# A change to a kernel

A Trainium2 kernel in raw Bass. Each change is traced through the code before it is run; then its result is given, and at the end why.

## The inputs

The reference program's inputs, by name, type and shape:

~~~text
L0_attn_x: float32 [1, 2048, 128]
L0_attn_Wq: float32 [128, 128]
L0_attn_Wk: float32 [128, 128]
L0_attn_Wv: float32 [128, 128]
L0_attn_Wqkv: float32 [384, 128]
L0_attn_bqkv: float32 [384]
L0_attn_Wop: float32 [32, 128]
L0_attn_W2: float32 [1, 32]
L0_attn_b2: float32 [1]
L0_ffn_Wqkv: float32 [6, 128, 3072]
L0_ffn_q_scale: float32 [6, 64]
L0_ffn_k_scale: float32 [6, 64]
L0_ffn_Wo: float32 [6, 1024, 128]
L0_ffn_ln_g: float32 [6, 128]
L0_ffn_ln_b: float32 [6, 128]
L0_ffn_W1: float32 [6, 128, 682]
L0_ffn_b1: float32 [6, 682]
L0_ffn_W2: float32 [6, 341, 128]
L0_ffn_b2: float32 [6, 128]
~~~

## The kernel

This version passes the check below. Parts that the changes do not touch are left out, as marked.

~~~python
from contextlib import ExitStack
import concourse.bass as bass
from concourse import mybir
F32 = mybir.dt.float32
I32 = mybir.dt.int32
BF16 = mybir.dt.bfloat16
ALU = mybir.AluOpType
ACT = mybir.ActivationFunctionType
AX = mybir.AxisListType.X
P = 128
L = 2048
D = 128
HALF = D // 2
TILES = L // P
DEPTH = 6
HEADS = 16
DH = 64
PAIRS = HEADS // 2
INNER = HEADS * DH
WIN = 32
WINS = P // WIN
SLOTS = 2 * WIN
HID = int(D * 4 * 2 / 3)
HCH = (HID + P - 1) // P
CHUNK = [min(P, HID - c * P) for c in range(HCH)]
UNITS = DEPTH * TILES
DUOS = UNITS // 2
W2T = 2 * P
PAD = WIN
EPS = 1e-5
QK_SCALE = 8.0
NEG = -1e30
MAGIC = float(0x5F3759DF - (1 << 22) - (1 << 31))
FOLD_STEP = 9
LN_PARTS = ((0, 0, 16), (1, 0, 12), (1, 12, 16), (2, 0, 4), (2, 4, 8), (2, 8, 12), (2, 12, 16))
STEPS = UNITS + 7
GH = 4
GD = D // GH
LEARNED = 32
WINDOWS = (32.0, 64.0, 128.0, 256.0)
BIG = 1e18
class Step:
    def __init__(self, s, block):
        self.s, self.block = s, block
    def on(self, lag):
        return 0 <= self.s - lag < UNITS
    def unit(self, lag):
        return self.s - lag
    def tiles(self, u):
        return self.block * UNITS + min(max(u + 1, 0), UNITS)
    def duo_on(self, lag):
        return (self.s - lag) % 2 == 0 and 0 <= (self.s - lag) // 2 < DUOS
    def duo(self, lag):
        return (self.s - lag) // 2
    def duos(self, d):
        return self.block * DUOS + min(max(d + 1, 0), DUOS)
    def roots(self, s):
        full = self.block * (UNITS + 3)
        return full + (max(s + 1, 0) if s < UNITS else UNITS + min((s - UNITS) // 2 + 1, 3))
def folded_at(st):
    if st.block or not st.on(0):
        return None
    u = st.unit(0)
    if 1 <= u <= 4:
        return 0, u - 1
    layer, phase = u // TILES + 1, u % TILES - FOLD_STEP
    return (layer, phase) if layer < DEPTH and 0 <= phase < 4 else None
def shifts(block, u):
    return block * (UNITS // 3) + u // 3 + 1 if u >= 0 else 0
def duo_col(d):
    return PAD + d % (TILES // 2) * W2T
def duo_layer(d):
    return d // (TILES // 2)
def wait(eng, sem, value):
    if value > 0:
        eng.wait_ge(sem, value)
def steps(block, body):
    for s in range(STEPS):
        body(Step(s, block))
def build(nc, x, fWqkv, fqs, fks, fWo, fg, fb, fW1, fb1, fW2, fb2,
          aWqT, aWqkvT, abqkT, abv, aWopT, aW2T, ab2,
          c_rope, c_decay, c_mask, c_ident, c_dist, out):
    vo_scr = nc.dram_tensor("vo_scr", (DEPTH, P, HEADS * D), F32, kind="Internal").ap()
    w1_scr = nc.dram_tensor("w1_scr", (DEPTH, P, 2 * HID), F32, kind="Internal").ap()
    ctx = ExitStack()
    with ctx:
        def sb(name, shape, dt=F32):
            return ctx.enter_context(nc.sbuf_tensor(name, shape, dt))
        def sem(name):
            return ctx.enter_context(nc.semaphore(name))
        x_res = sb("x_res", [P, TILES, D])
        stream = sb("stream", [P, PAD + L + 2])
        spare = sb("spare", [P, P], BF16)
# ... lines 94 to 113 left out
        ARENA = 30400
        arena = sb("arena", [P, ARENA])
        used = [0]
        def carve(n):
            a = arena[:, used[0]:used[0] + n]
            used[0] += n
            assert used[0] <= ARENA, used[0]
            return a
# ... lines 122 to 131 left out
        prob_t = carve(INNER)
        g_t = [carve(HEADS * W2T).rearrange("p (h j t) -> p h j t", h=HEADS, j=2) for _ in range(2)]
        xn = carve(W2T)
        xn_t = carve(W2T)
        gelu = carve(HCH * W2T).rearrange("p (c t) -> p c t", c=HCH)
        hid = carve(HCH * W2T).rearrange("p (c t) -> p c t", c=HCH)
        small0 = used[0]
        junk = carve(2 * P)
# ... lines 140 to 146 left out
        small1 = used[0]
        table = [carve(4 * DH) for _ in range(3)]
        f_wv, f_wo, f_wvt = carve(INNER), carve(INNER), carve(INNER)
        used[0] = stage0
        ln_scratch = carve(TILES * D)
        mask_in = hid.rearrange("p c t -> p (c t)")[:, 0:4 * SLOTS].rearrange("p (e t k) -> p e t k", e=2, t=2)
        used[0] = 0
        g_q = carve(L)
        g_k = carve(L)
        g_v = carve(L).rearrange("p (t d) -> p t d", d=D)
        g_dist = carve(L)
        g_s = [[carve(L) for _ in range(2)] for _ in range(2)]
        g_pt = [carve(L) for _ in range(GH)]
        g_mask = [[carve(L) for _ in range(2)],
                  [w_vo[:, 1].rearrange("p h n -> p (h n)"), w_qk[:, 1, :]]]
        g_relu, g_in = g_pt[0], g_pt[1]
        g_xt, g_h = g_s[0][0], g_s[0][1][:, 0:512]
        g_w = carve(D + 3 * D + LEARNED + 1)
        g_w2 = carve(GH)
        g_bqk = carve(2)
        g_bv = carve(D)
        g_b2 = carve(1)
        g_thr = carve(TILES * GH).rearrange("p (t h) -> p t h", h=GH)
        g_dx = carve(TILES)
        g_mx = carve(2 * 2 * 4).rearrange("p (b e c) -> p b e c", b=2, e=2)
        g_nm = carve(2 * 2).rearrange("p (b e) -> p b e", b=2)
        g_sum = carve(GH * 2)
        g_rs = carve(GH * 2)
        g_ot = carve(P)
        G_UNITS = TILES * GH // 2
        g_chunks, g_groups = [], []
        for n in range(G_UNITS):
            keys = L - n // 2 * P
            widths = [min(512, keys - c) for c in range(0, keys, 512)]
            first = len(g_chunks) and g_chunks[-1][-1][0] + 1
            g_chunks.append([(first + c, c, w) for c, w in enumerate(widths)])
            first = len(g_groups) and g_groups[-1][-1][0] + 1
            g_groups.append([(first + e * len(widths) + c, e, c, w) for e in range(2) for c, w in enumerate(widths)])
        ln_between = arena[:, 2 * L:3 * L]
        def ln_tile(n, t):
            if n == 2:
                c0 = (3 - t // 4) * 512 + t % 4 * D
                return g_dist[:, c0:c0 + D]
            return (ln_scratch, ln_between)[n][:, t * D:(t + 1) * D]
        A = ctx.enter_context(nc.psum_tensor("ps_a", [P, 1024], F32))
        TT = ctx.enter_context(nc.psum_tensor("ps_t", [P, 1024], F32))
        T = [TT[:, n * 512:(n + 1) * 512] for n in range(2)]
        S = ctx.enter_context(nc.psum_tensor("ps_s", [P, 1024], F32))
        H = [ctx.enter_context(nc.psum_tensor(f"ps_h{n}", [P, 512], F32)) for n in range(2)]
        def s_bank(k, e):
            return (A, S)[k % 2][:, e * 512:e * 512 + 512]
        def t_bank(gidx):
            return (T[0], T[1], H[1][:])[gidx % 3]
        def start_bank(g):
            return (T[0], T[1], S[:, 0:512], S[:, 512:1024])[g]
        def post_banks(g):
            return ((T[0], T[1]), (A[:, 0:512], A[:, 512:1024]), (T[0], T[1]), (S[:, 0:512], S[:, 512:1024]))[g]
        def ln_bank(n, g):
            return (A[:, 0:512], A[:, 512:1024], T[0], T[1])[g] if n == 1 else start_bank(g)
        (const_in, gain_in, late_in, id_in, x_in, w0_in, w1_in, w_in, g_win, zero_done, misc_done, cast_done, out_done) = map(
            sem, "const_in gain_in late_in id_in x_in w0_in w1_in w_in g_win zero_done misc_done cast_done out_done".split())
        shifted = [sem(f"shifted{n}") for n in range(3)]
        spare_done = sem("spare_done")
        start_lo, start_hi = map(sem, "start_lo start_hi".split())
        (ln_stats, ln_mv, ln_rstd, ln_norm, ln_ps, ln_lo) = map(
            sem, "ln_stats ln_mv ln_rstd ln_norm ln_ps ln_lo".split())
        post_ps, post_add, stream_in = map(sem, "post_ps post_add stream_in".split())
        fold_in, wvt_ps, wvt_sb, vo_ps, vo_sb, bias_ps, bias_sb, w1g_done, fold_out0, fold_out1 = map(
# ... lines 215 to 232 left out
        g_tps, g_pt_sb, g_ops, g_otsb, g_ops2, g_rsd, g_upd = map(
            sem, "g_tps g_pt_sb g_ops g_otsb g_ops2 g_rsd g_upd".split())
        CONST_DMAS, GAIN_DMAS, LATE_DMAS = 6, 7, 15
        G_DMAS = 7 + GH
        def weights_in(block, layer):
            return 16 * 2 * layer if block == 0 else 16 * (2 * (DEPTH - 1) + 8 + 4 * max(layer - 1, 0))
        block = ctx.enter_context(nc.Block())
        @block.sync
        def _(sp):
            for t0 in range(0, TILES, 4):
                sp.dma_start(x_res[:, t0:t0 + 4, :],
                             x[0].rearrange("(t p) d -> p t d", p=P)[:, t0:t0 + 4, :]).then_inc(x_in, 16)
            def load_fold(layer):
                sp.dma_start(f_wv, fWqkv[layer][:, 2 * INNER:3 * INNER]).then_inc(fold_in, 16)
                sp.dma_start(f_wo.rearrange("p (c n) -> p c n", c=PAIRS),
                             fWo[layer].rearrange("(c p) n -> p c n", p=P)).then_inc(fold_in, 16)
            def load_w1(layer):
                sp.dma_start(w_1[:, layer % 2, :], fW1[layer]).then_inc(w1_in, 16)
            def load_w2(layer, landed):
                sp.dma_start(w_2[:, layer % 2, :].rearrange("p (c n) -> p c n", c=HCH), fW2[layer]).then_inc(landed, 16)
            def load_qk(layer):
                sp.dma_start(w_qk[:, layer % 2, :], fWqkv[layer][:, 0:2 * INNER]).then_inc(w_in, 16)
                load_w2(layer, w_in)
            def load_folded(layer):
                sp.dma_start(w_vo[:, layer % 2].rearrange("p h n -> p (h n)"), vo_scr[layer]).then_inc(w_in, 16)
                sp.dma_start(w_1[:, layer % 2, :], w1_scr[layer]).then_inc(w_in, 16)
            def load_gain(l0, l1, landed):
                gain = qk_gain[:].rearrange("p l (a h d) -> p l a h d", a=4, h=2)
                for a, src in ((0, fqs), (2, fks)):
                    row = src.rearrange("l (h d) -> l h d", h=2)
                    sp.dma_start(qk_gain[:, l0:l1, a * DH:(a + 1) * DH], src[l0:l1].partition_broadcast(P))\
                      .then_inc(landed, 16)
                    for h in range(2):
                        sp.dma_start(gain[:, l0:l1, a + 1, h, :], row[l0:l1, 1 - h, :].partition_broadcast(P))\
                          .then_inc(landed, 16)
            sp.dma_start(ident[:], c_ident).then_inc(id_in, 16)
# ... lines 269 to 280 left out
            for c in range(HCH):
                for e in range(2):
                    sp.dma_start(b1_in[0:CHUNK[c], :, c, e],
                                 fb1[:, e * HID + c * P:e * HID + c * P + CHUNK[c]].rearrange("l k -> k l"),
                                 allow_slow_non_contiguous=True)\
                      .then_inc(late_in, 16)
            load_w2(0, late_in)
            def shift_rows(st):
                u = st.unit(0)
                here, above = x_win[u % 3], x_win[(u - 1) % 3]
                sp.wait_ge(xw_sb, st.tiles(u))
                wait(sp, mean_ps, st.tiles(u - 3))
                sp.dma_start(here[WIN:P, 0, :], here[0:P - WIN, 1, :]).then_inc(shifted[u % 3], 16)
                sp.dma_start(here[0:WIN, 0, :], above[P - WIN:P, 1, :]).then_inc(shifted[u % 3], 16)
            def store_folded(layer):
                sp.wait_ge(vo_sb, 2 * layer + 2)
                sp.wait_ge(w1g_done, layer + 1)
                sp.dma_start(vo_scr[layer], w_vo[:, layer % 2].rearrange("p h n -> p (h n)"))\
                  .then_inc(fold_out[layer % 2], 16)
                sp.dma_start(w1_scr[layer], w_1[:, layer % 2, :]).then_inc(fold_out[layer % 2], 16)
# ... lines 301 to 322 left out
            def second_stack(st):
                if not st.on(0):
                    return
                u = st.unit(0)
                shift_rows(st)
                layer, t = u // TILES + 1, u % TILES
                if 2 <= layer < DEPTH and t == 8:
                    sp.wait_ge(y2_ps, DUOS + (layer - 1) * TILES // 2)
                    load_qk(layer)
                    load_folded(layer)
# ... lines 333 to 337 left out
            for dst, src in ((g_dist, c_dist), (g_w[:, 0:D], aWqT), (g_w[:, D:4 * D], aWqkvT),
                             (g_w[:, 4 * D:4 * D + LEARNED], aWopT),
                             *((g_w[g * LEARNED:(g + 1) * LEARNED, 4 * D + LEARNED:4 * D + LEARNED + 1], aW2T)
                               for g in range(GH)),
                             (g_bqk, abqkT), (g_bv, abv.partition_broadcast(P)), (g_b2, ab2.partition_broadcast(P))):
                sp.dma_start(dst, src).then_inc(g_win, 16)
# ... lines 344 to 349 left out
            for g in range(4):
                sp.wait_ge(post_add, 4 + g + 1)
                sp.dma_start(out[0].rearrange("(t p) d -> p t d", p=P)[:, 4 * g:4 * g + 4, :],
                             x_res[:, 4 * g:4 * g + 4, :]).then_inc(out_done, 16)
            sp.wait_ge(out_done, 4 * 16)
        @block.gpsimd
        def _(pool):
            pool.memset(half_pow[:], -0.5).then_inc(misc_done, 1)
            def layer_norm_rstd(part):
                n, t0, t1 = LN_PARTS[part]
                pool.wait_ge(ln_mv, part + 1)
                pool.tensor_scalar(rstd[:, t0:t1], mv[:, t0:t1, 1], EPS, None, ALU.add).then_inc(ln_rstd, 1)
                pool.wait_ge(ln_rstd, 2 * part + 1)
                pool.tensor_tensor(rstd[:, t0:t1], rstd[:, t0:t1], half_pow[:, t0:t1], ALU.pow).then_inc(ln_rstd, 1)
            def make_table(st, u):
                wait(pool, t1_k, st.tiles(u - 3))
                wait(pool, sw_k, st.tiles(u - 3))
                if st.block == 0 and u == 4:
                    pool.wait_ge(late_in, 16 * LATE_DMAS)
                pool.tensor_tensor(table[u % 3], rope[:, u % TILES, :], qk_gain[:, u // TILES, :], ALU.mult)\
                    .then_inc(table_ready, 1)
            def body(st):
                def swap_halves(u, n, raw_s, sw_s):
                    tab = table[u % 3][:, (2 * n + 1) * DH:(2 * n + 2) * DH]
                    pool.wait_ge(table_ready, st.tiles(u))
                    pool.wait_ge(raw_s, st.tiles(u))
                    pool.tensor_tensor(swapped.rearrange("p (c d) -> p c d", d=DH),
                                       raw[n].rearrange("p (c d) -> p c d", d=DH),
                                       tab.unsqueeze(1).to_broadcast([P, HEADS, DH]), ALU.mult).then_inc(sw_s, 1)
                def add_swapped(u, n, sw_s, t1_s, add_s):
                    r = rot[n][u % 2]
                    pool.wait_ge(sw_s, st.tiles(u))
                    pool.wait_ge(t1_s, st.tiles(u))
                    pool.tensor_tensor(r, r, swapped, ALU.add).then_inc(add_s, 1)
                def normalise(u, n, add_s, rot_s):
                    r = rot[n][u % 2].rearrange("p (h d) -> p h d", d=DH)
                    pool.wait_ge(add_s, st.tiles(u))
                    pool.wait_ge(root_done, st.roots(u))
                    pool.tensor_tensor(r, r, rn[u % 2][:, n * HEADS:(n + 1) * HEADS].unsqueeze(2)
                                       .to_broadcast([P, HEADS, DH]), ALU.mult).then_inc(rot_s, 1)
# ... lines 390 to 401 left out
            def zero_blocks():
                pool.memset(arena[:, 0:zeroed], 0.0).then_inc(zero_done, 1)
# ... lines 404 to 419 left out
        def _(dve):
            def layer_norm_stats(part):
                n, t0, t1 = LN_PARTS[part]
                for t in range(t0, t1):
                    last = dve.bn_stats(stats[:, t, :], x_res[:, t, :])
                last.then_inc(ln_stats, 1)
                dve.wait_ge(ln_stats, part + 1)
                for t in range(t0, t1):
                    last = dve.bn_aggr(mv[:, t, :], stats[:, t, :])
                last.then_inc(ln_mv, 1)
            def layer_norm(part):
                n, t0, t1 = LN_PARTS[part]
                dve.wait_ge(ln_rstd, 2 * part + 2)
                dve.wait_ge(ln_mv, part + 1)
                for t in range(t0, t1):
                    done = dve.tensor_scalar(ln_tile(n, t), x_res[:, t, :], mv[:, t, 0:1],
                                             rstd[:, t:t + 1], ALU.subtract, ALU.mult)
                    if t % 4 == 3:
                        done.then_inc(ln_norm, 1)
            def post(n, g):
                dve.wait_ge(post_ps, 4 * n + g + 1)
                for h, bank in enumerate(post_banks(g)):
                    dst = x_res[:, 4 * g:4 * g + 4, h * HALF:(h + 1) * HALF]
                    last = dve.scalar_tensor_tensor(dst, bank[:, 0:4 * HALF].rearrange("p (t d) -> p t d", t=4),
                                                    0.5, dst, ALU.mult, ALU.add)
                last.then_inc(post_add, 1)
            root_steps = [0]
            def roots(st):
                s = st.unit(1)
                a, b = (0 if st.on(1) else 2 * HEADS), (2 * HEADS + 2 if st.duo_on(7) else 2 * HEADS)
                half, t, r = (H[1][:, W2T + n * 64 + a:W2T + n * 64 + b] for n in range(3))
                y, u, dst = ny[:, a:b], nu[:, a:b], rn[s % 2][:, a:b]
                def chained(op):
                    op.then_inc(root_step, 1)
                    root_steps[0] += 1
                    dve.wait_ge(root_step, root_steps[0])
                if s % 2:
                    wait(dve, y1_ps, st.duos((s - 5) // 2))
                else:
                    wait(dve, mix_ps, st.duos((s - 4) // 2))
                if st.on(1):
                    dve.wait_ge(red_q, st.tiles(s))
                    dve.wait_ge(red_k, st.tiles(s))
                    wait(dve, rot_k, st.tiles(s - 2))
                    chained(dve.tensor_scalar(H[1][:, W2T:W2T + 2 * HEADS], ss[:, 0:2 * HEADS], 1e-24, 0.5, ALU.max, ALU.mult))
                if st.duo_on(7):
                    d = st.duo(7)
                    dve.wait_ge(var_done, st.duos(d))
                    wait(dve, xn_done, st.duos(d - 1))
                    chained(dve.tensor_scalar(H[1][:, W2T + 2 * HEADS:W2T + b], ss[:, 2 * HEADS:b], EPS, 0.5, ALU.add, ALU.mult))
                chained(dve.tensor_scalar(y.bitcast(I32), half.bitcast(I32), -0.5, MAGIC, ALU.mult, ALU.add))
                chained(dve.tensor_tensor(t, half, y, ALU.mult))
# ... lines 472 to 478 left out
            def body(st):
                s3 = S[:].rearrange("p (h k) -> p h k", k=SLOTS)
                def first_part(u, n, raw_s, turned, t1_s):
                    tab = table[u % 3][:, 2 * n * DH:(2 * n + 1) * DH]
                    dve.wait_ge(raw_s, st.tiles(u))
                    dve.wait_ge(table_ready, st.tiles(u))
                    wait(dve, turned, 2 * st.tiles(u - 2))
                    dve.tensor_tensor(rot[n][u % 2].rearrange("p (h d) -> p h d", d=DH),
                                      A[:].rearrange("p (h d) -> p h d", d=DH),
                                      tab.unsqueeze(1).to_broadcast([P, HEADS, DH]), ALU.mult).then_inc(t1_s, 1)
                def sums(u, n, sq_s, red_s):
                    dve.wait_ge(sq_s, st.tiles(u))
                    dve.tensor_reduce(ss[:, n * HEADS:(n + 1) * HEADS], square[n].rearrange("p (h d) -> p h d", d=DH),
                                      AX, ALU.add).then_inc(red_s, 1)
                def hidden(d, c):
                    k = CHUNK[c]
                    dve.wait_ge(gelu_done, HCH * st.duos(d - 1) + c + 1)
                    wait(dve, y2_ps, st.duos(d - 1))
                    dve.scalar_tensor_tensor(hid[0:k, c, :], H[0][0:k, 0:W2T], b1[0:k, duo_layer(d), c, 0:1],
                                             gelu[0:k, c, :], ALU.add, ALU.mult).then_inc(hid_done, 1)
                u, even = st.unit(0), st.s % 2 == 0
# ... lines 500 to 510 left out
                if even and st.duo_on(6):
                    d = st.duo(6)
                    c0 = duo_col(d)
                    dve.wait_ge(y1_ps, st.duos(d))
                    lo, hi = stream[0:HALF, c0:c0 + W2T], stream[HALF:P, c0 + 1:c0 + 1 + W2T]
                    dve.tensor_tensor(lo, H[1][0:HALF, 0:W2T], lo, ALU.add)
                    dve.tensor_tensor(hi, H[1][HALF:P, 0:W2T], hi, ALU.add).then_inc(res1, 1)
                if st.on(2):
                    dve.wait_ge(max_done, st.tiles(v))
# ... lines 520 to 547 left out
                if st.s == UNITS + 6:
                    post(st.block, 2)
                    if st.block == 0:
                        dve.wait_ge(post_add, 3)
                        layer_norm_stats(1)
                if folded_at(st) and folded_at(st)[1] == 3:
                    fold_gain(folded_at(st)[0])
                if even and st.duo_on(8):
                    d = st.duo(8)
                    c0, b = duo_col(d), duo_layer(d)
                    dve.wait_ge(y2_ps, st.duos(d))
                    lo, hi = stream[0:HALF, c0:c0 + W2T], stream[HALF:P, c0 + 1:c0 + 1 + W2T]
                    dve.scalar_tensor_tensor(lo, H[0][0:HALF, W2T:2 * W2T], b2_col[0:HALF, b:b + 1], lo,
                                             ALU.add, ALU.add)
                    dve.scalar_tensor_tensor(hi, H[0][HALF:P, W2T:2 * W2T], b2_col[HALF:P, b:b + 1], hi,
                                             ALU.add, ALU.add).then_inc(res2, 1)
            def start(n, blk):
                for g in range(4):
                    c0 = PAD + g * 512
                    dve.wait_ge(ln_ps, 4 * n + g + 1)
                    dve.tensor_copy(stream[HALF:P, c0 + 1:c0 + 513], start_bank(g)[HALF:P, :]).then_inc(start_hi, 1)
            def fold_bias(layer):
                if layer == 0:
                    dve.wait_ge(late_in, 16 * LATE_DMAS)
                dve.wait_ge(bias_ps, layer + 1)
                hb = TT[:, 0:HCH * 2].rearrange("p (c e) -> p c e", c=HCH)
                dve.tensor_tensor(b1[:, layer, 0:2, :], hb[:, 0:2, :], b1_in[:, layer, 0:2, :], ALU.add)
                dve.tensor_tensor(b1[0:CHUNK[2], layer, 2, :], hb[0:CHUNK[2], 2, :], b1_in[0:CHUNK[2], layer, 2, :],
                                  ALU.add).then_inc(bias_sb, 1)
            def fold_gain(layer):
                dve.wait_ge(bias_ps, layer + 1)
                dve.tensor_scalar(w_1[:, layer % 2, :], w_1[:, layer % 2, :], ln_g[:, layer:layer + 1], None,
                                  ALU.mult).then_inc(w1g_done, 1)
# ... lines 581 to 583 left out
            dve.wait_ge(x_in, 64)
            layer_norm_stats(0)
            layer_norm(0)
            start(0, 0)
            dve.wait_ge(id_in, 16)
# ... lines 589 to 594 left out
            dve.wait_ge(post_add, 4)
            layer_norm_stats(2)
            dve.wait_ge(sw_k, UNITS)
            dve.wait_ge(sq_k, UNITS)
            layer_norm(1)
            layer_norm(2)
            dve.wait_ge(g_win, 16 * G_DMAS)
            dve.tensor_reduce(g_w2, ident[:].rearrange("p (g k) -> p g k", g=GH), AX, ALU.add).then_inc(g_w2_done, 1)
            dve.wait_ge(g_w2_done, 1)
            dve.tensor_scalar(g_w2, g_w2, g_w[:, 4 * D + LEARNED:4 * D + LEARNED + 1], None, ALU.mult)\
               .then_inc(g_w2_done, 1)
            def keys_and_values(g):
                cols = slice(g * 512, (g + 1) * 512)
                dve.wait_ge(g_k_ps, g + 1)
                dve.tensor_scalar(g_k[:, cols], (S[:, 512:1024], T[1])[g % 2], g_bqk[:, 1:2], None, ALU.add)\
                   .then_inc(g_k_sb, 1)
            def values(g):
                dve.wait_ge(g_v_ps, g + 1)
                dve.tensor_tensor(g_v[:, 4 * g:4 * g + 4, :],
                                  A[:, g % 2 * 512:g % 2 * 512 + 512].rearrange("p (t d) -> p t d", d=D),
                                  g_bv.unsqueeze(1).to_broadcast([P, 4, D]), ALU.add).then_inc(g_v_sb, 1)
            for g in range(4):
                dve.wait_ge(g_qin_sb, g + 1)
                dve.tensor_scalar(g_relu[:, g * 512:(g + 1) * 512], g_in[:, g * 512:(g + 1) * 512], 0.0, None, ALU.max)\
                   .then_inc(g_relu_sb, 1)
            for g in range(2):
                keys_and_values(g)
            dve.wait_ge(g_zps, 1)
            dve.tensor_scalar(g_dx.rearrange("p (g k) -> p g k", g=GH),
                              H[0][:, 0:TILES].rearrange("p (k g) -> p g k", g=GH), g_b2, None, ALU.add)\
               .then_inc(g_zc, 1)
            keys_and_values(2)
            dve.wait_ge(g_zc, 2)
            dve.tensor_scalar(g_dx, g_dx, 1.0, None, ALU.add).then_inc(g_zc, 1)
            dve.wait_ge(g_zc, 3)
            dve.reciprocal(g_dx, g_dx).then_inc(g_zc, 1)
            dve.wait_ge(g_zc, 4)
            for h in range(GH):
                last = dve.tensor_scalar(g_thr[:, :, h], g_dx, float(L), WINDOWS[h], ALU.mult, ALU.add)
            last.then_inc(g_thr_done, 1)
            dve.wait_ge(g_thr_done, 1)
            keys_and_values(3)
            def update(t):
                dve.wait_ge(g_ops2, t + 1)
                b = t % 2
                dve.reciprocal(g_rs[:, GH * b:GH * b + GH], g_sum[:, GH * b:GH * b + GH]).then_inc(g_rsd, 1)
                dve.wait_ge(g_rsd, t + 1)
                for h in range(GH):
                    c = slice(h * GD, (h + 1) * GD)
                    last = dve.scalar_tensor_tensor(x_res[:, t, c], H[0][:, W2T + h * GD:W2T + (h + 1) * GD],
                                                    g_rs[:, GH * b + h:GH * b + h + 1], x_res[:, t, c],
                                                    ALU.mult, ALU.add)
                last.then_inc(g_upd, 1)
                if t % 4 == 1 and t > 4:
                    layer_norm(2 + t // 4)
                if t % 4 == 3:
                    dve.wait_ge(g_upd, t + 1)
                    layer_norm_stats(3 + t // 4)
            def mask_rows(n, e):
                t, keys = n // 2, L - n // 2 * P
                h = n % 2 * 2 + e
                dve.tensor_scalar(g_mask[n % 2][e][:, 0:keys], g_dist[:, 0:keys], g_thr[:, t, h:h + 1], -BIG,
                                  ALU.is_gt, ALU.mult).then_inc(g_msk, 1)
            def masked_scores(n):
                b = n % 2
                last = len(g_chunks[n]) - 1
                dve.wait_ge(g_msk, 2 * n + 2)
                if n >= 2:
                    dve.wait_ge(g_tps, g_groups[n - 2][-1][0] + 1)
                for k, c, w in g_chunks[n]:
                    for e in range(2):
                        cols = slice(c * 512, c * 512 + w)
                        dve.wait_ge(g_sps, 2 * k + e + 1)
                        dve.tensor_tensor_reduce(g_s[b][e][:, cols], s_bank(k, e)[:, 0:w], g_mask[b][e][:, cols],
                                                 2.0 / float(L) ** 0.5, -3.0e38, ALU.add, ALU.max,
                                                 g_mx[:, b, e, c:c + 1]).then_inc(g_smx, 1)
                    if n + 1 < G_UNITS and 1 <= c < last:
                        mask_rows(n + 1, c - 1)
                    if c == 0 and last > 0 and n >= 4 and n % 2 == 0:
                        update((n - 4) // 2)
                dve.wait_ge(g_smx, 2 * g_chunks[n][-1][0] + 2)
                dve.tensor_reduce(g_nm[:, b, :], g_mx[:, b, :, 0:len(g_chunks[n])], AX, ALU.max, negate=True)\
                   .then_inc(g_nmx, 1)
                if last == 0 and n % 2 == 0:
                    update((n - 4) // 2)
                if n + 1 < G_UNITS:
                    for e in range(max(last - 1, 0), 2):
                        mask_rows(n + 1, e)
            mask_rows(0, 0)
            mask_rows(0, 1)
            for g in range(4):
                values(g)
            dve.wait_ge(y2_ps, DUOS)
            dve.wait_ge(fold_out[1], 32 * DEPTH // 2)
            for n in range(G_UNITS + 4):
                if n < G_UNITS:
                    masked_scores(n)
                elif n % 2 == 0:
                    update((n - 4) // 2)
            layer_norm(6)
            start(2, 1)
            steps(1, body)
            post(1, 3)
        @block.scalar
        def _(act):
            def body(st):
                def hidden(d, c):
                    k = CHUNK[c]
                    act.wait_ge(h_ps, HCH * st.duos(d - 1) + c + 1)
                    wait(act, hid_done, HCH * st.duos(d - 1))
                    act.activation(gelu[0:k, c, :], H[0][0:k, W2T:2 * W2T], ACT.Gelu,
                                   bias=b1[0:k, duo_layer(d), c, 1:2]).then_inc(gelu_done, 1)
                def keep_raw(u, n, proj_s, sw_s, sq_s, raw_s):
                    act.wait_ge(proj_s, st.tiles(u))
                    wait(act, sw_s, st.tiles(u - 1))
                    wait(act, sq_s, st.tiles(u - 1))
                    dst = raw[n].rearrange("p (c h d) -> p c h d", h=2, d=DH // 2)
                    src = A[:].rearrange("p (c h d) -> p c h d", h=2, d=DH // 2)
                    for h in range(2):
                        last = act.activation(dst[:, :, h, :], src[:, :, 1 - h, :], ACT.Copy)
                    last.then_inc(raw_s, 1)
                def squared(u, n, raw_s, red_s, sq_s):
                    wait(act, red_s, st.tiles(u - 1))
                    act.wait_ge(raw_s, st.tiles(u))
                    act.activation(square[n], raw[n], ACT.Square).then_inc(sq_s, 1)
                def queries(v, n):
                    act.wait_ge(qt_ps, 2 * st.tiles(v) - 1 + n)
                    wait(act, scores_ps, st.tiles(v - 1))
                    act.activation(q_t[:, n * 512:(n + 1) * 512], T[n], ACT.Copy).then_inc(qt_sb, 1)
                u, even = st.unit(0), st.s % 2 == 0
                if not even and st.duo_on(7):
                    d = st.duo(7)
# ... lines 727 to 744 left out
                if not even and st.duo_on(7):
                    d = st.duo(7)
                    act.wait_ge(xnt_ps, st.duos(d))
                    wait(act, h_ps, HCH * st.duos(d - 1))
                    act.activation(xn_t, H[0][:, 0:W2T], ACT.Copy).then_inc(xnt_sb, 1)
                if st.on(1):
                    queries(u - 1, 0)
# ... lines 752 to 812 left out
            def start(n, blk):
                for g in range(4):
                    c0 = PAD + g * 512
                    act.wait_ge(ln_ps, 4 * n + g + 1)
                    act.activation(stream[0:HALF, c0:c0 + 512], start_bank(g)[0:HALF, :], ACT.Copy).then_inc(start_lo, 1)
            start(0, 0)
            steps(0, body)
            def turned(g):
                act.wait_ge(ln_ps, 4 + g + 1)
                act.activation(g_xt[:, g * 512:(g + 1) * 512], ln_bank(1, g), ACT.Copy).then_inc(ln_lo, 1)
            def query_input(g):
                act.wait_ge(g_qin, g + 1)
                act.activation(g_in[:, g * 512:(g + 1) * 512], A[:, g % 2 * 512:g % 2 * 512 + 512], ACT.Copy)\
                   .then_inc(g_qin_sb, 1)
# ... lines 827 to 834 left out
            def queries(g):
                act.wait_ge(g_q_ps, g + 1)
                act.activation(g_q[:, g * 512:(g + 1) * 512], (S[:, 0:512], T[0])[g % 2], ACT.Identity,
                               bias=g_bqk[:, 0:1]).then_inc(g_q_sb, 1)
            queries(0)
            queries(1)
            act.wait_ge(g_hps, 1)
            act.activation(g_h, H[1][:], ACT.Copy).then_inc(g_hsb, 1)
            queries(2)
            act.wait_ge(g_zc, 1)
            act.activation(g_dx, g_dx, ACT.Exp, scale=-1.0).then_inc(g_zc, 1)
            queries(3)
            for n in range(G_UNITS + 2):
                if n >= 3 and n % 2 == 1:
                    t = (n - 3) // 2
                    act.wait_ge(g_ops, t + 1)
                    wait(act, g_ops2, t)
                    act.activation(g_ot, H[0][:, 0:P], ACT.Copy).then_inc(g_otsb, 1)
                if 1 <= n <= G_UNITS:
                    t, pair = (n - 1) // 2, (n - 1) % 2
                    wait(act, g_ops, t)
                    for gidx, e, c, w in g_groups[n - 1]:
                        act.wait_ge(g_tps, gidx + 1)
                        act.activation(g_pt[2 * pair + e][:, c * 512:c * 512 + w], t_bank(gidx)[:, 0:w], ACT.Copy)\
                           .then_inc(g_pt_sb, 1)
                if n < G_UNITS:
                    t = n // 2
                    act.wait_ge(g_nmx, n + 1)
                    if t >= 2:
                        act.wait_ge(g_rsd, t - 1)
                    for e in range(2):
                        h = n % 2 * 2 + e
                        row = g_s[n % 2][e][:, 0:L - t * P]
                        act.activation(row, row, ACT.Exp, bias=g_nm[:, n % 2, e:e + 1],
                                       accum_out=g_sum[:, GH * (t % 2) + h:GH * (t % 2) + h + 1]).then_inc(g_exp, 1)
            start(2, 1)
            steps(1, body)
        @block.tensor
        def _(pe):
            def ln_transposes(n, g):
                pe.wait_ge(ln_norm, 4 * n + g + 1)
                for k in range(4):
                    last = pe.transpose(ln_bank(n, g)[:, k * P:(k + 1) * P], ln_tile(n, 4 * g + k), ident[:])
                last.then_inc(ln_ps, 1)
            def turn_over(bank, n):
                for _ in range(n):
                    pe.matmul(bank, spare[:], spare[:].unsqueeze(1).to_broadcast([P, 4, P]), start=True, stop=True)
            def post(n, g):
                pe.wait_ge(res2, n * DUOS + DUOS - TILES // 2 + 2 * g + 2)
                if g == 0:
                    pe.wait_ge(mean_t, (n + 1) * UNITS)
                elif g == 1:
                    pe.wait_ge(mean_a, (n + 1) * UNITS)
                elif g == 2:
                    pe.wait_ge(post_add, 4 * n + 1)
                for k in range(4):
                    c0 = PAD + (4 * g + k) * P
                    lo, hi = post_banks(g)
                    pe.transpose(lo[:, k * HALF:(k + 1) * HALF], stream[0:HALF, c0:c0 + P], ident[0:HALF, 0:HALF])
                    last = pe.transpose(hi[:, k * HALF:(k + 1) * HALF], stream[HALF:P, c0 + 1:c0 + P + 1],
                                        ident[HALF:P, HALF:P])
                last.then_inc(post_ps, 1)
            def fold(layer, phase):
                par = layer % 2
                if phase == 0:
                    pe.wait_ge(fold_in, 32 * (layer + 1))
                    for c in range(PAIRS):
                        last = pe.transpose(TT[:, c * P:(c + 1) * P], f_wv[:, c * P:(c + 1) * P], ident[:])
                    last.then_inc(wvt_ps, 1)
                elif phase < 3:
                    pe.wait_ge(wvt_sb, layer + 1)
                    for c in range(4 * phase - 4, 4 * phase):
                        for e in range(2):
                            r = slice(e * DH, (e + 1) * DH)
                            col = e * 512 + c % 4 * D
                            last = pe.matmul(TT[:, col:col + D], f_wvt[r, c * P:(c + 1) * P],
                                             f_wo[r, c * D:(c + 1) * D], start=True, stop=True)
                    last.then_inc(vo_ps, 1)
                else:
                    pe.wait_ge(w1_in, 16 * (layer + 1))
                    if layer == 0:
                        pe.wait_ge(const_in, 16 * CONST_DMAS)
                    for c in range(HCH):
                        for e in range(2):
                            off = e * HID + c * P
                            last = pe.matmul(TT[0:CHUNK[c], c * 2 + e:c * 2 + e + 1], w_1[:, par, off:off + CHUNK[c]],
                                             ln_b[:, layer:layer + 1], start=True, stop=True)
                    last.then_inc(bias_ps, 1)
            def fold_read(layer, phase):
                if phase == 0:
                    pe.wait_ge(wvt_sb, layer + 1)
                elif phase < 3:
                    pe.wait_ge(vo_sb, 2 * layer + phase)
                else:
                    pe.wait_ge(bias_sb, layer + 1)
            def body(st):
                def transposes(src, s):
                    for n in range(2):
                        for c in range(4 * n, 4 * n + 4):
                            last = pe.transpose(T[n][:, c % 4 * P:(c % 4 + 1) * P], src[:, c * P:(c + 1) * P], ident[:])
                        last.then_inc(s, 1)
                def project(u, part, sem_out):
                    c0 = PAD + u % TILES * P
                    for n in range(2):
                        off = part * INNER + n * 512
                        last = pe.matmul(A[:, n * 512:(n + 1) * 512], stream[:, c0:c0 + P],
                                         w_qk[:, u // TILES % 2, off:off + 512], start=True, stop=True)
                    last.then_inc(sem_out, 1)
                def means(v):
                    src = prob_t.rearrange("p (h k t) -> p k h t", h=HEADS, k=2)
                    for k in range(2):
                        for w in range(WINS):
                            r = slice(w * WIN, (w + 1) * WIN)
                            dst = (A, TT)[w // 2][:, w % 2 * 512:(w % 2 + 1) * 512]
                            last = pe.matmul(dst, x_win[v % 3][r, k, :], src[r, k], start=(k == 0), stop=(k == 1))
                    last.then_inc(mean_ps, 1)
                def mixed(d, heads):
                    for h in heads:
                        last = pe.matmul(H[1][:, 0:W2T], w_vo[:, duo_layer(d) % 2, h, :],
                                         g_t[d % 2][:, h].rearrange("p j t -> p (j t)"),
                                         start=(h == 0), stop=(h == HEADS - 1))
                    return last
                def hidden(d, c):
                    k = CHUNK[c]
                    if c:
                        pe.wait_ge(hid_done, HCH * st.duos(d - 1) + c)
                    for e in range(2):
                        off = e * HID + c * P
                        last = pe.matmul(H[0][0:k, e * W2T:(e + 1) * W2T], w_1[:, duo_layer(d) % 2, off:off + k],
                                         xn_t, start=True, stop=True)
                    last.then_inc(h_ps, 1)
                u, even = st.unit(0), st.s % 2 == 0
                folded = folded_at(st)
                if st.on(0):
                    if u % TILES == 0:
                        if st.block == 0 and u == 0:
                            pe.wait_ge(w0_in, 16)
                            pe.wait_ge(stream_in, 1)
                        else:
                            pe.wait_ge(w_in, weights_in(st.block, u // TILES))
                    if u >= TILES:
# ... lines 976 to 992 left out
                if drained and not even:
                    turn_over(S[:, 0:512], 4 if st.s == UNITS + 3 else 12)
                if not even and st.s > UNITS and st.duo_on(5):
                    d = st.duo(5)
# ... lines 997 to 1033 left out
                if even and st.duo_on(6):
# ... lines 1035 to 1037 left out
                    for j in range(2):
                        c0 = duo_col(d) + j * P
                        last = pe.matmul(H[0][:, j * P:(j + 1) * P], stream[:, c0:c0 + P], center[:],
                                         start=True, stop=True)
                    last.then_inc(cen_ps, 1)
                if not even and st.duo_on(7):
# ... lines 1044 to 1057 left out
                if even and st.duo_on(8):
# ... lines 1059 to 1063 left out
                    for c in range(HCH):
                        last = pe.matmul(H[0][:, W2T:2 * W2T], w_2[0:CHUNK[c], duo_layer(d) % 2, c * D:(c + 1) * D],
                                         hid[0:CHUNK[c], c, :], start=(c == 0), stop=(c == HCH - 1))
                    last.then_inc(y2_ps, 1)
# ... lines 1068 to 1093 left out
                if st.on(1):
# ... lines 1095 to 1099 left out
                    for e in range(2):
                        for w in range(WINS):
                            g = (w + e) % WINS
                            pe.matmul(S[w * WIN:(w + 1) * WIN, e * 512:(e + 1) * 512],
                                      ident_b[g * WIN:(g + 1) * WIN, g * WIN:(g + 1) * WIN],
                                      mask[g * WIN:(g + 1) * WIN, e, min(v % TILES, 1):min(v % TILES, 1) + 1, :]
                                      .to_broadcast([WIN, 8, SLOTS]), start=True, stop=True, skip_group_check=True)
                    wait(pe, halo, st.tiles(v - 1))
                    for n in range(2):
                        pe.wait_ge(kt_sb, 2 * st.tiles(v) - 1 + n)
                        for c in range(4 * n, 4 * n + 4):
                            for w in range(WINS):
                                for e in range(2):
                                    r = slice(e * DH, (e + 1) * DH)
                                    col = e * 512 + c * SLOTS
                                    last = pe.matmul(S[w * WIN:(w + 1) * WIN, col:col + SLOTS],
                                                     q_t[r, c * P + w * WIN:c * P + (w + 1) * WIN],
                                                     k_t[v % 2][r, c, w * WIN:w * WIN + SLOTS],
                                                     start=False, stop=True, skip_group_check=True)
                    last.then_inc(scores_ps, 1)
            pe.wait_ge(id_in, 16)
# ... lines 1121 to 1127 left out
            for g in range(3):
                if g < 2:
                    pe.wait_ge(post_add, 2)
                else:
                    pe.wait_ge(post_add, 3)
                ln_transposes(1, g)
            pe.wait_ge(g_win, 16 * G_DMAS)
            for g in range(4):
# ... lines 1136 to 1139 left out
                pe.matmul(A[:, (g % 2) * 512:(g % 2) * 512 + 512], g_w[:, 0:D], g_xt[:, g * 512:(g + 1) * 512],
                          start=True, stop=True).then_inc(g_qin, 1)
            def queries_keys(g):
                cols = slice(g * 512, (g + 1) * 512)
                pe.wait_ge(g_qin_sb, g + 1)
                wait(pe, g_q_sb, g - 1)
                pe.matmul((S[:, 0:512], T[0])[g % 2], g_w[:, D:2 * D], g_in[:, cols], start=True, stop=True)\
                  .then_inc(g_q_ps, 1)
                wait(pe, g_k_sb, g - 1)
                pe.matmul((S[:, 512:1024], T[1])[g % 2], g_w[:, 2 * D:3 * D], g_in[:, cols], start=True, stop=True)\
                  .then_inc(g_k_ps, 1)
            def values(g):
                wait(pe, g_qin_sb, 4)
                wait(pe, g_v_sb, g - 1)
                for k in range(4):
                    t = 4 * g + k
                    last = pe.matmul(A[:, g % 2 * 512 + k * D:g % 2 * 512 + (k + 1) * D], g_in[:, t * P:(t + 1) * P],
                                     g_w[:, 3 * D:4 * D], start=True, stop=True)
                last.then_inc(g_v_ps, 1)
            queries_keys(0)
            queries_keys(1)
            pe.wait_ge(g_relu_sb, 4)
            for g in range(4):
                last = pe.matmul(H[1][g * LEARNED:(g + 1) * LEARNED, :], g_w[:, 4 * D:4 * D + LEARNED],
                                 g_relu[:, g * 512:(g + 1) * 512], start=True, stop=True)
            last.then_inc(g_hps, 1)
            queries_keys(2)
            pe.wait_ge(g_hsb, 1)
            pe.wait_ge(g_w2_done, 2)
            for k in range(4):
                last = pe.matmul(H[0][:, k * GH:(k + 1) * GH], g_h[:, k * P:(k + 1) * P], g_w2, start=True, stop=True)
            last.then_inc(g_zps, 1)
            queries_keys(3)
            for g in range(4):
                if g == 2:
                    turn_over(H[1][:], 8)
                values(g)
            turn_over(H[1][:], 6)
            pe.wait_ge(g_q_sb, 4)
            pe.wait_ge(g_k_sb, 4)
            pe.wait_ge(g_v_sb, 4)
            def scores(n, chunk):
                k, c, w = chunk
                t = n // 2
                wait(pe, g_smx, 2 * (k - 1))
                for e in range(2):
                    h = n % 2 * 2 + e
                    r = slice(h * GD, (h + 1) * GD)
                    pe.matmul(s_bank(k, e)[:, 0:w], g_q[r, t * P:(t + 1) * P],
                              g_k[r, t * P + c * 512:t * P + c * 512 + w], start=True, stop=True).then_inc(g_sps, 1)
            def transpose_group(n, group):
                gidx, e, c, w = group
                pe.wait_ge(g_exp, 2 * n + e + 1)
                wait(pe, g_pt_sb, gidx - 2)
                for k in range(w // P):
                    last = pe.transpose(t_bank(gidx)[:, k * P:(k + 1) * P],
                                        g_s[n % 2][e][:, c * 512 + k * P:c * 512 + (k + 1) * P], ident[:])
                last.then_inc(g_tps, 1)
            def attend(t):
                pe.wait_ge(g_pt_sb, g_groups[2 * t + 1][-1][0] + 1)
                pe.wait_ge(g_zc, 1)
                wait(pe, g_upd, t)
                for k in range(TILES - t):
                    for h in range(GH):
                        c = slice(h * GD, (h + 1) * GD)
                        last = pe.matmul(H[0][c, 0:P], g_v[:, t + k, c], g_pt[h][:, k * P:(k + 1) * P],
                                         start=(k == 0), stop=(k == TILES - t - 1), skip_group_check=True)
                last.then_inc(g_ops, 1)
            stream_of_chunks = [(n, chunk) for n in range(G_UNITS) for chunk in g_chunks[n]]
            issued = 0
            for n in range(G_UNITS + 4):
                groups = g_groups[n - 1] if 1 <= n <= G_UNITS else []
                here = g_chunks[min(n, G_UNITS - 1)][-1][0] + 1
                ahead = min(g_chunks[n - 1][-1][0] + 3 if n else 2, len(stream_of_chunks)) if n < G_UNITS else issued
                while issued < ahead:
                    scores(*stream_of_chunks[issued])
                    issued += 1
                if n >= 3 and n % 2 == 1 and (n - 3) // 2 < TILES:
                    attend((n - 3) // 2)
                if n >= 4 and n % 2 == 0:
                    t = (n - 4) // 2
                    pe.wait_ge(g_otsb, t + 1)
                    wait(pe, g_upd, t)
                    pe.transpose(H[0][:, W2T:W2T + P], g_ot, ident[:]).then_inc(g_ops2, 1)
                for i in range(0, len(groups), 2):
                    for group in groups[i:i + 2]:
                        transpose_group(n - 1, group)
                    if issued < here:
                        scores(*stream_of_chunks[issued])
                        issued += 1
                while issued < here:
                    scores(*stream_of_chunks[issued])
                    issued += 1
            pe.wait_ge(g_pt_sb, g_groups[-1][-1][0] + 1)
            pe.wait_ge(g_smx, 2 * g_chunks[-1][-1][0] + 2)
            for g in range(4):
                ln_transposes(2, g)
            pe.wait_ge(zero_done, 2)
            steps(1, body)
            post(1, 3)
def constants():
# ... lines 1241 to 1252 left out
    decay = np.tile(base ** (P // (WIN // 2)), 4).astype(np.float32)[:, None]
# ... lines 1254 to 1261 left out
def kernel(**inputs):
# ... lines 1263 to 1279 left out
    args = {k: nc.dram_tensor(k, v.shape, mybir.dt.from_np(v.dtype), kind="ExternalInput").ap()
            for k, v in arrays.items()}
    out = nc.dram_tensor("out", (1, L, D), F32, kind="ExternalOutput").ap()
# ... lines 1283 to 1286 left out
~~~

## The check

Each version is built for the chip and then run in the instruction-level simulator with its race detector on. The run must end, and the outputs must be finite and agree with the reference within bounds. A version can fail by a data race, a semaphore race, a deadlock, NaN or inf, wrong values, a read of memory that it has not written, or a refusal by the build. The simulator fills memory that was never written with NaN and refuses most reads of bytes that still belong to an earlier tile. The race detector takes semaphore waits and drains, with what follows from them, as order. Queue order serves between TensorE's matmuls and transposes, except in the row-tile case below; on another engine it does not order a compute instruction's write after an earlier compute instruction's read, whatever the distance. It also counts as data races, when nothing orders them, two engines on one PSUM bank and 32-partition quadrant, reads included; two matmuls from different row tiles of one tiling mode into one bank and quadrant; and two Pool instructions in which different Q7 cores both read or both write the same 16 partitions, the cores being counted from each operand's start partition. A wait on an engine's compute instruction covers its earlier compute instructions. Most reads of SBUF or PSUM bytes last written under another tensor's name are refused, padding included.

## Change 1, to the kernel above

~~~diff
--- before.py
+++ after.py
@@ -32,7 +32,8 @@
 NEG = -1e30
 MAGIC = float(0x5F3759DF - (1 << 22) - (1 << 31))
 FOLD_STEP = 9
-LN_PARTS = ((0, 0, 16), (1, 0, 12), (1, 12, 16), (2, 0, 4), (2, 4, 8), (2, 8, 12), (2, 12, 16))
+LN_PARTS = ((0, 0, 16), (1, 0, 12), (1, 12, 16), (2, 0, 4), (2, 12, 16), (2, 4, 8), (2, 8, 12))
+G_ORDER = [t for k in range(TILES // 2) for t in (k, TILES - 1 - k)]
 STEPS = UNITS + 7
 GH = 4
 GD = D // GH
@@ -176,7 +177,7 @@
         G_UNITS = TILES * GH // 2
         g_chunks, g_groups = [], []
         for n in range(G_UNITS):
-            keys = L - n // 2 * P
+            keys = L - G_ORDER[n // 2] * P
             widths = [min(512, keys - c) for c in range(0, keys, 512)]
             first = len(g_chunks) and g_chunks[-1][-1][0] + 1
             g_chunks.append([(first + c, c, w) for c, w in enumerate(widths)])
@@ -636,23 +637,24 @@
             keys_and_values(3)
             def update(t):
                 dve.wait_ge(g_ops2, t + 1)
-                b = t % 2
+                b, tile = t % 2, G_ORDER[t]
                 dve.reciprocal(g_rs[:, GH * b:GH * b + GH], g_sum[:, GH * b:GH * b + GH]).then_inc(g_rsd, 1)
                 dve.wait_ge(g_rsd, t + 1)
                 for h in range(GH):
                     c = slice(h * GD, (h + 1) * GD)
-                    last = dve.scalar_tensor_tensor(x_res[:, t, c], H[0][:, W2T + h * GD:W2T + (h + 1) * GD],
-                                                    g_rs[:, GH * b + h:GH * b + h + 1], x_res[:, t, c],
+                    last = dve.scalar_tensor_tensor(x_res[:, tile, c], H[0][:, W2T + h * GD:W2T + (h + 1) * GD],
+                                                    g_rs[:, GH * b + h:GH * b + h + 1], x_res[:, tile, c],
                                                     ALU.mult, ALU.add)
                 last.then_inc(g_upd, 1)
-                if t % 4 == 1 and t > 4:
-                    layer_norm(2 + t // 4)
-                if t % 4 == 3:
+                if t in (6, 7, 14, 15):
                     dve.wait_ge(g_upd, t + 1)
-                    layer_norm_stats(3 + t // 4)
+                    layer_norm_stats(3 + (6, 7, 14, 15).index(t))
+                if t == 14:
+                    layer_norm(3)
+                    layer_norm(4)
             def mask_rows(n, e):
-                t, keys = n // 2, L - n // 2 * P
-                h = n % 2 * 2 + e
+                t = G_ORDER[n // 2]
+                keys, h = L - t * P, n % 2 * 2 + e
                 dve.tensor_scalar(g_mask[n % 2][e][:, 0:keys], g_dist[:, 0:keys], g_thr[:, t, h:h + 1], -BIG,
                                   ALU.is_gt, ALU.mult).then_inc(g_msk, 1)
             def masked_scores(n):
@@ -675,7 +677,7 @@
                 dve.wait_ge(g_smx, 2 * g_chunks[n][-1][0] + 2)
                 dve.tensor_reduce(g_nm[:, b, :], g_mx[:, b, :, 0:len(g_chunks[n])], AX, ALU.max, negate=True)\
                    .then_inc(g_nmx, 1)
-                if last == 0 and n % 2 == 0:
+                if last == 0 and n >= 4 and n % 2 == 0:
                     update((n - 4) // 2)
                 if n + 1 < G_UNITS:
                     for e in range(max(last - 1, 0), 2):
@@ -691,6 +693,7 @@
                     masked_scores(n)
                 elif n % 2 == 0:
                     update((n - 4) // 2)
+            layer_norm(5)
             layer_norm(6)
             start(2, 1)
             steps(1, body)
@@ -864,7 +867,7 @@
                         act.wait_ge(g_rsd, t - 1)
                     for e in range(2):
                         h = n % 2 * 2 + e
-                        row = g_s[n % 2][e][:, 0:L - t * P]
+                        row = g_s[n % 2][e][:, 0:L - G_ORDER[t] * P]
                         act.activation(row, row, ACT.Exp, bias=g_nm[:, n % 2, e:e + 1],
                                        accum_out=g_sum[:, GH * (t % 2) + h:GH * (t % 2) + h + 1]).then_inc(g_exp, 1)
             start(2, 1)
@@ -872,7 +875,7 @@
         @block.tensor
         def _(pe):
             def ln_transposes(n, g):
-                pe.wait_ge(ln_norm, 4 * n + g + 1)
+                pe.wait_ge(ln_norm, 4 * n + ((1, 3, 4, 4)[g] if n == 2 else g + 1))
                 for k in range(4):
                     last = pe.transpose(ln_bank(n, g)[:, k * P:(k + 1) * P], ln_tile(n, 4 * g + k), ident[:])
                 last.then_inc(ln_ps, 1)
@@ -1180,7 +1183,7 @@
             pe.wait_ge(g_v_sb, 4)
             def scores(n, chunk):
                 k, c, w = chunk
-                t = n // 2
+                t = G_ORDER[n // 2]
                 wait(pe, g_smx, 2 * (k - 1))
                 for e in range(2):
                     h = n % 2 * 2 + e
@@ -1199,11 +1202,12 @@
                 pe.wait_ge(g_pt_sb, g_groups[2 * t + 1][-1][0] + 1)
                 pe.wait_ge(g_zc, 1)
                 wait(pe, g_upd, t)
-                for k in range(TILES - t):
+                tile = G_ORDER[t]
+                for k in range(TILES - tile):
                     for h in range(GH):
                         c = slice(h * GD, (h + 1) * GD)
-                        last = pe.matmul(H[0][c, 0:P], g_v[:, t + k, c], g_pt[h][:, k * P:(k + 1) * P],
-                                         start=(k == 0), stop=(k == TILES - t - 1), skip_group_check=True)
+                        last = pe.matmul(H[0][c, 0:P], g_v[:, tile + k, c], g_pt[h][:, k * P:(k + 1) * P],
+                                         start=(k == 0), stop=(k == TILES - tile - 1), skip_group_check=True)
                 last.then_inc(g_ops, 1)
             stream_of_chunks = [(n, chunk) for n in range(G_UNITS) for chunk in g_chunks[n]]
             issued = 0
~~~

### Trace

1. The hunks, in order.
 - `LN_PARTS` parts 4 to 6 become tiles 12–15, 4–7 and 8–11. `G_ORDER` = 0,15,1,14,2,13,3,12,4,11,5,10,6,9,7,8.
 - `keys` in the `g_chunks`/`g_groups` tables comes from `G_ORDER[n // 2]`.
 - `update(t)` writes `x_res[:, tile, :]`. Stats run at t = 6, 7, 14, 15, and `layer_norm(3)` and `(4)` run at t = 14.
 - `mask_rows` takes tile, `g_thr` index and width from `G_ORDER`.
 - The single-chunk `update` gains `n >= 4`.
 - `layer_norm(5)` is added before `layer_norm(6)`.
 - The ACT exp row width follows `G_ORDER[t]`.
 - `ln_transposes` gets thresholds (1,3,4,4) for n = 2.
 - `scores` and `attend` use the tile for `g_q`, `g_k` and `g_v`; semaphores keep the position t.

2. Tables. Chunks per unit by position: tile 0 has 4, 15 has 1, 1 has 4, 14 has 1, 2 has 4, 13 has 1, 3 has 4, 12 has 1, 4 has 3, 11 has 2, 5 has 3, 10 has 2, 6 has 3, 9 has 2, 7 has 3, 8 has 2. Global chunk indices: unit 0 has 0–3, unit 1 has 4–7, unit 2 has 8, unit 3 has 9, unit 4 has 10–13. The order is a permutation of the 16 tiles, so the total counts of chunks and groups, hence the final semaphore values, stay the same.

3. Does every use name the same tile? `scores` reads `g_q[r, t * P:...]` and `g_k` from `t * P + c * 512`. `mask_rows` uses `g_dist[:, 0:keys]` and `g_thr[:, t, h]`. The exp uses `L - G_ORDER[t] * P`, `attend` uses `g_v[:, tile + k, c]` with stop at `TILES - tile - 1`, and `update` writes `x_res[:, tile, c]`. The buffers indexed by position, `g_sum[GH * (t % 2) + h]` on ACT and `g_sum[:, GH * b...]` with `b = t % 2` on DVE, agree. For position 1, tile 15, `g_pt` is written in columns 0:128 and read for k = 0 only. The last position, tile 8, has 1024 keys, written as two 512-wide groups and read by 8 matmuls. Values are consistent.

4. Are masks written once per unit and before use? With last = 3 the c loop gives e = 0, 1 and the tail range(2,2) is empty. With last = 2 it gives e = 0 and the tail gives 1. With last = 1 or 0 the tail gives both. `g_msk >= 2 * n + 2` therefore holds for each n. A wide mask for unit 4 (1920 columns) overwrites `g_mask[0]`, read last by unit 2. DVE queue order does not order that write after the read, but unit 2 ended with `dve.wait_ge(g_smx, 2 * g_chunks[n][-1][0] + 2)`, which does.

5. `g_s` now grows again: unit 4 writes 1920 columns where unit 2 used 128. Columns 128 and up were last used by unit 0. `g_tps >= g_groups[n - 2][-1][0] + 1` covers unit 2's transposes and, TensorE completing its matmuls in order as the Trainium skill's TensorE page states, unit 0's too. The exps precede those transposes through `g_exp`. `g_mx` and `g_nm` are ordered by the same chain.

6. Score banks when a unit has one chunk. PE loop 2: `ahead` = 7 + 3 = 10, so chunks 8 and 9 go out; chunk 9 waits `g_smx >= 16`, that is chunks 0–7. Loop 3: `ahead` = 8 + 3 = 11, so chunk 10 (unit 4) goes out early, waiting for 18, chunks 0–8. Bank `s_bank(10)` was last read for chunk 8, so row tiles of different heads never overlap in a bank. None of these waits needs a later PE instruction.

7. Could loop 4 lock? Unit 4 sends chunk 11 after `g_smx >= 20` (chunks 0–9). Then the `g_ot` transpose waits `g_otsb >= 1`, which ACT gives at its loop 3 after `attend(0)` in PE loop 3. DVE `masked_scores(4)` does chunk 10, then `update(0)` waits `g_ops2 >= 1`, which that transpose raises. PE then transposes unit 3's two groups, needing ACT's exp of unit 3, which follows copies of unit 2's groups (PE loop 3) and `g_nmx >= 4` from the finished `masked_scores(3)`. Chunks 12 and 13 follow in the final while. No cycle.

8. Single-chunk even units 6, 10 and 14: `update((n - 4) // 2)` runs after the reduce. Unit 6: `update(1)` waits `g_ops2 >= 2`, raised in PE loop 6 after its early scores, which wait only for chunks of unit 5. ACT's exp of unit 6 waits `g_rsd >= 2` (t = 3), raised by that same `update(1)`, which needs ACT's loop 5 copy only. Unit 2 has last = 0 and n = 2; the added `n >= 4` keeps out `update(-1)`. Every even n from 4 to 30 updates once, n = 32 and 34 do t = 14 and 15.

9. Stats parts. At t = 6 the finished tiles are 0,15,1,14,2,13,3, so part 3 (0–3) is complete. At t = 7, tile 12 completes part 4 (12–15). At t = 14 tile 7 completes part 5 (4–7), and at t = 15 tile 8 completes part 6 (8–11). `dve.wait_ge(g_upd, t + 1)` covers the `x_res` writes. Part numbers rise in call order, so `ln_stats`, `ln_mv` and `part + 1` agree, and `layer_norm_rstd` indexes the same table. The Pool calls lie in lines 404 to 419, left out.

10. Is `g_dist` overwritten while masks still read it? `ln_tile(2, t)` places tiles 12–15 in columns 0:512, which every mask reads. `layer_norm(3)` and `(4)` run in `update(14)`, reached at n = 32 through the `elif`, after `masked_scores(31)`. That unit waited `g_msk >= 64`, so all 64 mask reads had completed. This closes the hazard, same-engine write after read included.

11. Does `layer_norm(4)` wait for something not yet started? It needs `ln_rstd >= 10` and `ln_mv >= 5`; stats 3 and 4 ran at t = 6 and 7, and part 5's stats were issued just before. `layer_norm(5)` and `(6)` come after `update(15)`, needing 12 and 14 on `ln_rstd`. `attend(15)` needs `g_upd >= 15`, raised before the layer norms in `update(14)`.

12. `ln_norm`: eight increments before, then part 3 (group 0) gives 9, part 4 (group 3) 10, part 5 (group 1) 11, part 6 (group 2) 12. The PE waits are 9, 11, 12, 12: each at or above its group's value, and ScalarE/VectorE queues are strict FIFO by the Trainium skill's TensorE page.

13. Mask rows in `w_vo[:, 1]` and `w_qk[:, 1, :]` are now wide up to unit 31 (1024 columns). The reload for the second block and the second arena zeroing are in left-out lines 344 to 349 and 404 to 419; the printed lines show no wait there that depends on a shrinking width, and totals have not changed.

14. Weighing: no fault appears in the printed code. The riskiest new access is `layer_norm(4)` writing `g_dist[:, 0:512]`, closed by its place at t = 14 after `dve.wait_ge(g_msk, 2 * n + 2)` of unit 31. The remaining doubt is an unseen early release of a mask or arena region. The forecast is a pass.

Verdict before the run: it passes the check (chance of passing: 87 in 100).

### Result

The version passed the check.

## Why change 1 passed

A near version failed with a data race:

~~~text
RaceCondition: Single-core race (core 0)
READ(arena) without proper synchronization with prior op WRITE(arena) which is DVE instruction #2530, but this READ is only synchronized with DVE instructions through #2528.
Prior Instruction I-11241 : DVE Reciprocal wait:S[g_ops2]>=0 out=[dt.float32@arena_set+29464:[[30400, 128], [1, 4]]] in=[dt.float32@arena_set+29456:[[30400, 128], [1, 4]]]  update:S[g_rsd]++1
[cut]
~~~

From that version to this one:

~~~diff
--- before.py
+++ after.py
@@ -678,5 +678,5 @@
                 dve.tensor_reduce(g_nm[:, b, :], g_mx[:, b, :, 0:len(g_chunks[n])], AX, ALU.max, negate=True)\
                    .then_inc(g_nmx, 1)
-                if last == 0 and n % 2 == 0:
+                if last == 0 and n >= 4 and n % 2 == 0:
                     update((n - 4) // 2)
                 if n + 1 < G_UNITS:
~~~

The place that could break most easily is DVE unit n = 2. `G_ORDER` puts tile 15 second, so unit 2 has one chunk: `last == 0`, n even. In the kernel before the change, single-chunk units come only at tiles 12 to 15, n from 24, so `(n - 4) // 2` was never negative. The added `n >= 4` restores that.

The near version lacks it, so unit 2 calls `update(-1)`. Its waits become `dve.wait_ge(g_ops2, 0)` and `dve.wait_ge(g_rsd, 0)`, which hold nothing. The message shows that call: a DVE Reciprocal with `wait:S[g_ops2]>=0`, four columns, updating `g_rsd`, output 8 past its input, as `g_sum[:, 4:8]` to `g_rs[:, 4:8]` would be for b = 1. The read synchronized only through #2528 is likely the first `scalar_tensor_tensor` reading `g_rs`; the cut message does not name it.

The rule is stated with the check and the message: a DVE read needs a wait covering the earlier DVE write, or an explicit drain between them. The Trainium skill's VectorE page agrees that a same-engine read-after-write is unsafe. For every real t, `dve.wait_ge(g_rsd, t + 1)` covers the reciprocal. The spurious call would also have raised `g_rsd` and `g_upd` by one (effect not run).

On a chip. No chip run of this version is shown, and a pass in the simulator leaves that open.

The trace in hindsight. The forecast was right. Step 8 decided it: "the added `n >= 4` keeps out `update(-1)`".

Step 7 is false where it says "Chunks 12 and 13 follow in the final while": chunk 12 goes out in `for i in range(0, len(groups), 2)` after the two transposes, and only chunk 13 in the while. Step 10 is false in "columns 0:512, which every mask reads": tile 15 reads 0:128, tile 14 0:256, tile 13 0:384. Its closing by `g_msk` at 64 stands.

Steps 9 and 13 rested on left-out lines (Pool's calls of `layer_norm_rstd`, the reload of `w_vo` and `w_qk`, the second zeroing); the pass settles these for the checker.

To carry over. When a loop's units are reordered, recheck each branch keyed on a unit's size rather than its index: an early small unit can reach a delayed call with a negative index, whose `wait_ge` values fall to zero.
